# A change to a kernel

A Trainium2 kernel in Tile for eight cores. Each change is traced through the code before it is run; then its result is given, and at the end why.

## The inputs

From the reference program:

~~~python
kernel_name = 'mk_adj_resnorm_d4_adj_r2_918bee'
~~~

The reference program's inputs, by name, type and shape, before any split over the cores:

~~~text
x: bfloat16 [32, 256, 128]
adj: bfloat16 [32, 256, 256]
L0_gnn_W_t: bfloat16 [128, 128]
L0_gnn_b_t: bfloat16 [128]
L0_gnn_W_h: bfloat16 [128, 128]
L0_gnn_theta: bfloat16 [128, 128]
L1_gnn_eps: bfloat16 [1]
L1_gnn_W1: bfloat16 [128, 256]
L1_gnn_b1: bfloat16 [256]
L1_gnn_W2: bfloat16 [256, 128]
L1_gnn_b2: bfloat16 [128]
L2_gnn_w_se: bfloat16 [3, 128]
L2_gnn_b_se: bfloat16 [3]
L2_gnn_conv1_w: bfloat16 [128, 128, 1]
L2_gnn_bn1_g: bfloat16 [128]
L2_gnn_bn1_b: bfloat16 [128]
L2_gnn_bn1_m: bfloat16 [128]
L2_gnn_bn1_v: bfloat16 [128]
L2_gnn_conv2_w: bfloat16 [128, 128, 17]
L2_gnn_bn2_g: bfloat16 [128]
L2_gnn_bn2_b: bfloat16 [128]
L2_gnn_bn2_m: bfloat16 [128]
L2_gnn_bn2_v: bfloat16 [128]
L2_gnn_w_msg: bfloat16 [128, 128]
L2_gnn_b_msg: bfloat16 [128]
L2_gnn_w_ih: bfloat16 [384, 256]
L2_gnn_b_ih: bfloat16 [384]
L2_gnn_w_hh: bfloat16 [384, 128]
L2_gnn_b_hh: bfloat16 [384]
L3_gnn_W_q: bfloat16 [128, 128]
L3_gnn_W_k: bfloat16 [128, 128]
L3_gnn_W_v: bfloat16 [128, 128]
L3_gnn_W_e: bfloat16 [8, 1]
L3_gnn_W_o: bfloat16 [128, 128]
~~~

## The kernel

This version passes the check below.

~~~python
import ml_dtypes
import numpy as np
from concourse import bass, mybir
from concourse.libnrt import ArmIdentity
from concourse.replica_groups import get_dma_mask_from_physical
BF = mybir.dt.bfloat16
F32 = mybir.dt.float32
ACT = mybir.ActivationFunctionType
ALU = mybir.AluOpType
AX = mybir.AxisListType
NBAT = 4
NB = 1
NG = NBAT // NB
W = NB * 256
NBLK = NB * 2
NEG = -1.0e30
LIMIT = 1.0e24
BOUND = 86.0
def input_shard_spec():
    c = ("core_a", "core_b", "hbm")
    return {"x": (c, None, None), "adj": (c, None, None)}
def _consts():
    bf = ml_dtypes.bfloat16
    eye = np.eye(128, dtype=np.float32)
    C = eye - 1.0 / 128
    J = np.full((128, 128), 1.0 / 128, np.float32)
    I3 = 3.0 * eye
    I2 = np.zeros((128, 2, 64), np.float32)
    for k in range(128):
        I2[k, :, k % 64] = 1.0
    pm = np.zeros((128, 2), np.float32)
    for k in range(128):
        pm[k, (k // 16) % 2] = 1.0
    blk = np.kron(np.eye(8, dtype=np.float32), np.ones((16, 16), np.float32))
    big = np.concatenate([eye, C, J, I3, I2.reshape(128, 128), pm, blk], axis=1)
    return big.astype(bf)
def kernel(tc, ins, outs):
    nc = tc.nc
    out = outs[0]
    from contextlib import ExitStack
    es = ExitStack()
    with es:
        const = es.enter_context(tc.tile_pool(name="const", bufs=1))
        wk = es.enter_context(tc.tile_pool(name="wk", bufs=4))
        ps = es.enter_context(tc.tile_pool(name="ps", bufs=4, space=bass.MemoryType.PSUM))
        pS = es.enter_context(tc.tile_pool(name="pS", bufs=4, space=bass.MemoryType.PSUM))
        def ct(shape, dt, name):
            return const.tile(shape, dt, name=name, tag=name)
        turn = {"n": 0, "mix": True}
        def psum(name="p", dt=F32, big=None):
            n = 512 if dt == F32 else 1024
            if big is None:
                turn["n"] += 1
                big = turn["mix"] and turn["n"] % 8 < 4
            if big:
                return pS.tile([128, n], dt, name=name, tag="S")
            return ps.tile([128, n], dt, name=name, tag="p")
        mm = nc.tensor.matmul
        keep = tc.keep_in_program_order
        cst = ct([128, 770], BF, "cst")
        cdram = nc.inline_tensor(_consts(), name="cst_table")
        x_sb = ct([128, NBAT, 2, 128], BF, "x_sb")
        adj_sb = ct([128, NBAT, 512], BF, "adj_sb")
        xr = ins["x"][:, :, :].rearrange("b (p q) d -> p b q d", q=2)
        ar = ins["adj"][:, :, :].rearrange("b (p q) m -> p b (q m)", q=2)
        w_h = ct([128, 128], BF, "w_h")
        w_t = ct([128, 128], BF, "w_t")
        theta = ct([128, 128], BF, "theta")
        btc = ct([128, 1], BF, "btc")
        ld = nc.sync.dma_start
        ldA = nc.scalar.dma_start
        ld(out=adj_sb[:, 0:1], in_=ar[:, 0:1])
        ldA(out=cst[:], in_=cdram[:])
        ldA(out=x_sb[:, 0:2], in_=xr[:, 0:2])
        ld(out=w_t[:], in_=ins["L0_gnn_W_t"][:, :])
        ld(out=theta[:], in_=ins["L0_gnn_theta"][:, :])
        ld(out=adj_sb[:, 1:2], in_=ar[:, 1:2])
        ld(out=w_h[:], in_=ins["L0_gnn_W_h"][:, :])
        ld(out=x_sb[:, 2:4], in_=xr[:, 2:4])
        ld(out=adj_sb[:, 2:4], in_=ar[:, 2:4])
        nc.gpsimd.dma_start(out=btc[:], in_=ins["L0_gnn_b_t"][:].rearrange("(d o) -> d o", o=1))
        every = [ct([128, 8, 256], BF, "every%d" % g) for g in range(NG)]
        chk = ct([128, NBAT], BF, "chk")
        chk1 = ct([1, NBAT], BF, "chk1")
        chk8 = ct([1, 8, NBAT], BF, "chk8")
        okt = ct([1, 1], mybir.dt.int32, "okt")
        mhalf = ct([128, NBAT * 2], F32, "mhalf")
        nc.vector.memset(mhalf[:], -0.5)
        warm = ct([128, 1], F32, "warm")
        nc.scalar.activation(out=warm[:], in_=mhalf[:, 0:1], func=ACT.Exp)
        VR = {}
        rows = ct([32, 128], BF, "rows")
        nc.vector.memset(rows[:], 0.0)
        order = [
            ("L1_gnn_b1", 2), ("L1_gnn_b2", 1),
            ("L2_gnn_bn1_g", 1), ("L2_gnn_bn2_g", 1), ("L2_gnn_bn1_b", 1), ("L2_gnn_bn2_b", 1),
            ("L2_gnn_bn1_m", 1), ("L2_gnn_bn2_m", 1), ("L2_gnn_bn1_v", 1), ("L2_gnn_bn2_v", 1),
            ("L2_gnn_b_ih", 3), ("L2_gnn_b_hh", 3),
        ]
        r = 0
        vec_dmas = []
        for nme, k in order:
            VR[nme] = r
            vec_dmas.append((rows[r:r + k, :], ins[nme][:].rearrange("(k d) -> k d", d=128)))
            r += k
        VR["w_se"] = r
        vec_dmas.append((rows[r:r + 3, :], ins["L2_gnn_w_se"][:, :]))
        w1 = ct([128, 256], BF, "w1")
        w2 = ct([128, 2, 128], BF, "w2")
        eps_b = ct([128, 1], BF, "eps_b")
        c1w = ct([128, 128], BF, "c1w")
        c2w = ct([128, 128, 17], BF, "c2w")
        wmsg = ct([128, 128], BF, "wmsg")
        wih = ct([128, 3, 256], BF, "wih")
        whh = ct([128, 3, 128], BF, "whh")
        wq = ct([128, 128], BF, "wq")
        wkk = ct([128, 128], BF, "wkk")
        wv = ct([128, 128], BF, "wv")
        wo = ct([128, 128], BF, "wo")
        we = ct([128, 8], BF, "we")
        bmsg = ct([128, 128], BF, "bmsg")
        nc.vector.memset(bmsg[:], 0.0)
        for o_, i_ in vec_dmas[:2]:
            ld(out=o_, in_=i_)
        ld(out=c2w[:], in_=ins["L2_gnn_conv2_w"][:, :, :])
        ld(out=w2[:], in_=ins["L1_gnn_W2"][:, :].rearrange("(k p) d -> p k d", p=128))
        ld(out=w1[:], in_=ins["L1_gnn_W1"][:, :])
        ld(out=eps_b[:], in_=ins["L1_gnn_eps"][:].rearrange("(o k) -> o k", o=1).broadcast_to([128, 1]))
        for o_, i_ in vec_dmas[2:]:
            ld(out=o_, in_=i_)
        ld(out=c1w[:], in_=ins["L2_gnn_conv1_w"][:, :, :].rearrange("o i k -> o (i k)"))
        ld(out=wmsg[:], in_=ins["L2_gnn_w_msg"][:, :])
        nc.gpsimd.dma_start(out=wih[:], in_=ins["L2_gnn_w_ih"][:, :].rearrange("(k p) d -> p k d", p=128))
        nc.gpsimd.dma_start(out=whh[:], in_=ins["L2_gnn_w_hh"][:, :].rearrange("(k p) d -> p k d", p=128))
        ld(out=bmsg[0:1, :], in_=ins["L2_gnn_b_msg"][:].rearrange("(o d) -> o d", o=1))
        ld(out=wq[:], in_=ins["L3_gnn_W_q"][:, :])
        ld(out=wkk[:], in_=ins["L3_gnn_W_k"][:, :])
        ld(out=wv[:], in_=ins["L3_gnn_W_v"][:, :])
        ld(out=wo[:], in_=ins["L3_gnn_W_o"][:, :])
        ld(out=we[:], in_=ins["L3_gnn_W_e"][:, :].rearrange("h o -> o h").broadcast_to([128, 8]))
        ident = cst[:, 0:128]
        Cc = cst[:, 128:256]
        Jm = cst[:, 256:384]
        I3 = cst[:, 384:512]
        I2 = cst[:, 512:640]
        pmb = cst[:, 640:642]
        blk = cst[:, 642:770]
        ones = ct([128, 128], BF, "ones")
        nc.vector.memset(ones[:], 1.0)
        h1p = ct([128, NBAT, 272], BF, "h1p")
        nc.vector.memset(h1p[:, :, 0:8], 0.0)
        nc.vector.memset(h1p[:, :, 264:272], 0.0)
        BDv = ct([128, NBAT, 4, 4, 34], BF, "BDv")
        U = ct([128, NBAT * 2, 96], BF, "U")
        nc.vector.memset(U[:], 0.0)
        nc.vector.memset(U[:, :, 11:13], 1.0)
        nc.vector.memset(U[:, :, 41:43], 1.0)
        nc.vector.memset(BDv[:], 0.0)
        nc.vector.memset(BDv[0:64, :, :, :, 16:17], 1.0)
        nc.vector.memset(BDv[64:128, :, :, :, 33:34], 1.0)
        pm = ct([128, 2], F32, "pm")
        nc.vector.tensor_copy(out=pm[:], in_=pmb)
        adjT = ct([128, NBAT, 2, 256], BF, "adjT")
        mskT = ct([128, NBAT, 2, 256], BF, "mskT")
        AM = ct([128, NBAT, 2, 2, 256], BF, "AM")
        xT = ct([128, NBAT * 256], BF, "xT")
        def rsq(dst, src, eps, t=None):
            n = dst.shape[1]
            if t is None:
                t = wk.tile([128, n], F32, name="rq", tag="rq")[:]
            nc.vector.tensor_scalar(out=t, in0=src, scalar1=eps, scalar2=None, op0=ALU.add)
            nc.gpsimd.tensor_tensor(out=dst, in0=t, in1=mhalf[:, 0:n], op=ALU.pow)
        normb = ct([128, NBAT * 2], BF, "normb")
        degs = ct([128, NBAT * 2], F32, "degs")
        xs = ct([128, NBAT * 2, 128], BF, "xs")
        def prep(g):
            b0 = g * NB
            for b in range(b0, b0 + NB):
                tp = psum("adjt", BF)
                for qm in range(2):
                    for qn in range(2):
                        o = (qm * 2 + qn) * 128
                        nc.tensor.transpose(
                            tp[:, o:o + 128],
                            adj_sb[:, b, qn * 256:(qn + 1) * 256].rearrange("p (m q) -> p q m", q=2)[:, qm, :],
                            ident)
                (nc.vector.tensor_copy if b < 2 else nc.scalar.copy)(
                    out=adjT[:, b].rearrange("p q n -> p (q n)"), in_=tp[:, 0:512])
            tp = psum("xt", BF)
            for k in range(NBLK):
                nc.tensor.transpose(tp[:, k * 128:(k + 1) * 128], x_sb[:, b0 + k // 2, k % 2, :], ident)
            nc.scalar.copy(out=xT[:, b0 * 256:b0 * 256 + W], in_=tp[:, 0:W])
            yield
            dp = psum("deg")
            for k in range(NBLK):
                for q in range(2):
                    mm(dp[:, k:k + 1], adjT[:, b0 + k // 2, q, (k % 2) * 128:(k % 2 + 1) * 128], ones[:, 0:1],
                       start=q == 0, stop=q == 1)
            rsq(normb[:, b0 * 2:b0 * 2 + NBLK], dp[:, 0:NBLK], 1e-6, degs[:, b0 * 2:b0 * 2 + NBLK])
            yield
        def prep_mask():
            keep(nc.vector.tensor_scalar(
                out=mskT[:], in0=adjT[:], scalar1=0.0, scalar2=NEG, op0=ALU.is_equal, op1=ALU.mult))
            for h in range(2):
                nc.sync.dma_start(out=AM[0:64, :, :, h, :], in_=adjT[h * 64:(h + 1) * 64])
                nc.sync.dma_start(out=AM[64:128, :, :, h, :], in_=mskT[h * 64:(h + 1) * 64])
        cols = ct([128, 32], F32, "cols")
        hb = ct([128, 8], F32, "hb")
        w_hn = ct([128, 128], BF, "w_hn")
        w2c = ct([128, 2, 128], BF, "w2c")
        I1 = ct([128, 128], BF, "I1")
        b2c = ct([128, 1], F32, "b2c")
        def prep_w0():
            nc.vector.tensor_scalar(out=hb[:, 0:1], in0=btc[:], scalar1=0.5, scalar2=None, op0=ALU.mult)
            nc.vector.tensor_scalar(out=w_hn[:], in0=w_h[:], scalar1=-1.0, scalar2=None, op0=ALU.mult)
        def col(nme, k=0):
            c = VR[nme] + k
            return cols[:, c:c + 1]
        def prep_w1():
            tp = psum("vt", BF)
            nc.tensor.transpose(tp[:, 0:32], rows[:], ident[0:32, 0:32])
            nc.vector.tensor_copy(out=cols[:], in_=tp[:, 0:32])
            sm = wk.tile([128, 2], F32, name="sm", tag="sm")
            keep(nc.vector.tensor_reduce(out=sm[:], in_=w2[:], axis=AX.X, op=ALU.add))
            nc.vector.tensor_scalar(out=sm[:], in0=sm[:], scalar1=1.0 / 128, scalar2=None, op0=ALU.mult)
            for k in range(2):
                nc.vector.tensor_scalar(out=w2c[:, k, :], in0=w2[:, k, :], scalar1=sm[:, k:k + 1], scalar2=None, op0=ALU.subtract)
            e1 = wk.tile([128, 1], F32, name="e1", tag="e1")
            keep(nc.vector.tensor_scalar(out=e1[:], in0=eps_b[:], scalar1=1.0, scalar2=None, op0=ALU.add))
            nc.vector.tensor_scalar(out=I1[:], in0=ident, scalar1=e1[:], scalar2=None, op0=ALU.mult)
            b2b = wk.tile([128, 1], BF, name="b2b", tag="b2b")
            nc.vector.tensor_copy(out=b2b[:], in_=col("L1_gnn_b2"))
            p = psum("b2")
            mm(p[:, 0:1], Cc, b2b[:], start=True, stop=True)
            nc.vector.tensor_copy(out=b2c[:], in_=p[:, 0:1])
        bnv = ct([128, 4], F32, "bnv")
        c1s = ct([128, 128], BF, "c1s")
        c1T = ct([128, 128], BF, "c1T")
        c2T = ct([128, 17, 128], BF, "c2T")
        wmT = ct([128, 128], BF, "wmT")
        wiT = ct([128, 2, 3, 128], BF, "wiT")
        whT = ct([128, 3, 128], BF, "whT")
        seT = ct([128, 3], BF, "seT")
        gb = ct([128, 4], F32, "gb")
        def prep_w2a():
            g_, b_, m_, v_ = (cols[:, VR["L2_gnn_bn1_" + z]:VR["L2_gnn_bn1_" + z] + 2] for z in "gbmv")
            rs = wk.tile([128, 2], F32, name="rs", tag="rs")
            rsq(rs[:], v_, 1e-5)
            nc.vector.tensor_tensor(out=bnv[:, 0:2], in0=rs[:], in1=g_, op=ALU.mult)
            t = wk.tile([128, 2], F32, name="rt", tag="rt")
            nc.vector.tensor_tensor(out=t[:], in0=m_, in1=bnv[:, 0:2], op=ALU.mult)
            nc.vector.tensor_tensor(out=bnv[:, 2:4], in0=b_, in1=t[:], op=ALU.subtract)
            nc.vector.tensor_scalar(out=c1s[:], in0=c1w[:], scalar1=bnv[:, 0:1], scalar2=None, op0=ALU.mult)
            nc.vector.tensor_copy(out=seT[:], in_=cols[:, VR["w_se"]:VR["w_se"] + 3])
            bi, bh = VR["L2_gnn_b_ih"], VR["L2_gnn_b_hh"]
            t = wk.tile([128, 2], F32, name="gt", tag="gt")
            nc.vector.tensor_tensor(out=t[:], in0=cols[:, bi:bi + 2], in1=cols[:, bh:bh + 2], op=ALU.add)
            nc.vector.tensor_scalar(out=gb[:, 0:2], in0=t[:], scalar1=0.5, scalar2=None, op0=ALU.mult)
            nc.vector.tensor_scalar(out=gb[:, 3:4], in0=cols[:, bh + 2:bh + 3], scalar1=0.5, scalar2=None, op0=ALU.mult)
            nc.vector.tensor_tensor(out=gb[:, 2:3], in0=cols[:, bi + 2:bi + 3], in1=gb[:, 3:4], op=ALU.add)
        def tr_into(srcs, dst_flat, scale=None, eng=None):
            n = len(srcs)
            for s in range(0, n, 8):
                m = min(8, n - s)
                tp = psum("wt", BF)
                for k in range(m):
                    nc.tensor.transpose(tp[:, k * 128:(k + 1) * 128], srcs[s + k], ident)
                dst = dst_flat[:, s * 128:(s + m) * 128]
                if scale is not None:
                    nc.scalar.activation(out=dst, in_=tp[:, 0:m * 128], func=ACT.Copy, scale=scale)
                else:
                    (eng or nc.vector.tensor_copy)(out=dst, in_=tp[:, 0:m * 128])
        def prep_w2b():
            tr_into([c1w_s[:] for c1w_s in (c1s,)], c1T[:])
            tr_into([wmsg[:]], wmT[:])
            c2f = c2T[:].rearrange("i t o -> i (t o)")
            for lo in range(0, 17, 4):
                hi = min(17, lo + 4)
                tr_into([c2w[:, :, t] for t in range(lo, hi)], c2f[:, lo * 128:hi * 128])
                yield
            for c in range(2):
                tr_into([wih[:, g, c * 128:(c + 1) * 128] for g in range(3)],
                        wiT[:, c].rearrange("i g o -> i (g o)"))
                yield
            tr_into([whh[:, g, :] for g in range(2)], whT[:, 0:2].rearrange("i g o -> i (g o)"))
            tr_into([whh[:, 2, :]], whT[:, 2], scale=0.5)
            yield
        wqT = ct([128, 128], BF, "wqT")
        wkT = ct([128, 128], BF, "wkT")
        wvT = ct([128, 128], BF, "wvT")
        woT = ct([128, 128], BF, "woT")
        WB = ct([128, 4, 128], BF, "WB")
        wqT0 = ct([128, 128], BF, "wqT0")
        pen = ct([128, 1], F32, "pen")
        eighth = ct([128, 1], F32, "eighth")
        nc.vector.memset(eighth[:], 0.125)
        def prep_w3():
            tr_into([wq[:]], wqT0[:], scale=0.25)
            tr_into([wkk[:]], wkT[:])
            tr_into([wv[:]], wvT[:])
            p = psum("wo")
            mm(p[:, 0:128], wo[:], Cc, start=True, stop=True)
            nc.vector.tensor_copy(out=woT[:], in_=p[:, 0:128])
            yield
            Gs = []
            for w_, nm in ((wqT0, "gq"), (wkT, "gk")):
                p = psum(nm)
                mm(p[:, 0:128], w_[:], w_[:], start=True, stop=True)
                G = wk.tile([128, 128], BF, name=nm, tag=nm)
                nc.vector.tensor_tensor(out=G[:], in0=p[:, 0:128], in1=blk, op=ALU.mult)
                Gs.append(G)
            yield
            p = psum("gt")
            mm(p[:, 0:128], Gs[0][:], Gs[1][:], start=True, stop=True)
            mm(p[:, 128:256], Gs[1][:], Gs[0][:], start=True, stop=True)
            T = wk.tile([128, 256], BF, name="gT", tag="gT")
            nc.scalar.copy(out=T[:], in_=p[:, 0:256])
            yield
            p = psum("gt2")
            mm(p[:, 0:128], T[:, 128:256], T[:, 0:128], start=True, stop=True)
            jT = wk.tile([128, 128], BF, name="jk", tag="jk")
            ssT = wk.tile([128, 1], BF, name="ssT", tag="ssT")
            with nc.allow_low_precision("a bound with margin"):
                nc.scalar.activation(out=jT[:], in_=p[:, 0:128], func=ACT.Square, accum_out=ssT[:])
            yield
            md = wk.tile([128, 2], F32, name="md", tag="md")
            nc.vector.tensor_reduce(out=md[:, 0:1], in_=we[:], axis=AX.X, op=ALU.max, apply_absolute_value=True)
            nc.vector.tensor_reduce(out=md[:, 1:2], in_=degs[:], axis=AX.X, op=ALU.max)
            nc.vector.tensor_tensor(out=md[:, 0:1], in0=md[:, 0:1], in1=md[:, 1:2], op=ALU.mult)
            p = psum("gh")
            mm(p[:, 0:1], blk, ssT[:], start=True, stop=True)
            hs8 = wk.tile([128, 1], F32, name="hs8", tag="hs8")
            nc.vector.tensor_copy(out=hs8[:], in_=p[:, 0:1])
            nc.gpsimd.tensor_tensor(out=hs8[:], in0=hs8[:], in1=eighth[:], op=ALU.pow)
            yield
            nc.vector.scalar_tensor_tensor(out=hs8[:], in0=hs8[:], scalar=128.0, in1=md[:, 0:1],
                                           op0=ALU.mult, op1=ALU.add)
            okp = wk.tile([128, 1], BF, name="okp", tag="okp")
            nc.vector.tensor_scalar(out=okp[:], in0=hs8[:], scalar1=BOUND, scalar2=None, op0=ALU.is_le)
            yield
            p = psum("ga")
            mm(p[:, 0:1], ones[:], okp[:], start=True, stop=True)
            fl = wk.tile([128, 1], F32, name="fl", tag="fl")
            nc.vector.tensor_scalar(out=fl[:], in0=p[:, 0:1], scalar1=127.5, scalar2=None, op0=ALU.is_ge)
            nc.vector.tensor_scalar(out=pen[:], in0=fl[:], scalar1=-1.0e30, scalar2=1.0e30, op0=ALU.mult, op1=ALU.add)
            nc.vector.tensor_scalar(out=wqT[:], in0=wqT0[:], scalar1=fl[:], scalar2=None, op0=ALU.mult)
            wes = wk.tile([128, 8], BF, name="wes", tag="wes")
            nc.vector.tensor_scalar(out=wes[:], in0=we[:], scalar1=fl[:], scalar2=None, op0=ALU.mult)
            yield
            nc.gpsimd.tensor_tensor(
                out=WB[0:64].rearrange("k g (a j) -> k g a j", a=2),
                in0=I2[0:64].rearrange("k (a j) -> k a j", a=2).unsqueeze(1).broadcast_to([64, 4, 2, 64]),
                in1=wes[0:64].rearrange("k (g a) -> k g a", a=2).unsqueeze(3).broadcast_to([64, 4, 2, 64]),
                op=ALU.mult)
            nc.gpsimd.tensor_copy(out=WB[64:128], in_=I2[64:128].unsqueeze(1).broadcast_to([64, 4, 128]))
        def bslice(g):
            return range(g * NB, (g + 1) * NB)
        def lnN(c_ps, dst, nm):
            ss = wt([128, NBLK], F32, "ss" + nm)
            junk = wt([128, 128], BF, "jk")
            for k in range(NBLK):
                nc.scalar.activation(out=junk[:], in_=c_ps[:, k * 128:(k + 1) * 128], func=ACT.Square,
                                     scale=float(128 ** -0.5), accum_out=ss[:, k:k + 1])
            yield
            rs = wt([128, NBLK], F32, "rsn")
            rsq(rs[:], ss[:], 1e-5)
            yield
            nc.vector.tensor_tensor(
                out=dst, in0=c_ps[:, 0:W].rearrange("p (k d) -> p k d", d=128),
                in1=rs[:].unsqueeze(2).broadcast_to([128, NBLK, 128]), op=ALU.mult)
        st = {}
        def wt(shape, dt, nm):
            return wk.tile(shape, dt, name=nm, tag=nm)
        def rowscale(rs):
            rb = psum("rb")
            for k in range(NBLK):
                mm(rb[:, k * 128:(k + 1) * 128], rs[:, k:k + 1].broadcast_to([128, 128]), ident, start=True, stop=True)
            return rb
        def L0(g):
            b0 = g * NB
            gs = slice(b0 * 256, b0 * 256 + W)
            nc.vector.tensor_tensor(
                out=xs[:, b0 * 2:b0 * 2 + NBLK, :], in0=x_sb[:, b0:b0 + NB].rearrange("p b q d -> p (b q) d"),
                in1=normb[:, b0 * 2:b0 * 2 + NBLK].unsqueeze(2).broadcast_to([128, NBLK, 128]), op=ALU.mult)
            nrm = wt([128, W], F32, "nrm")
            yield
            nbp = rowscale(normb[:, b0 * 2:b0 * 2 + NBLK])
            nc.scalar.copy(out=nrm[:], in_=nbp[:, 0:W])
            ap_ = psum("agg")
            for i, b in enumerate(bslice(g)):
                for q in range(2):
                    mm(ap_[:, i * 256:(i + 1) * 256], xs[:, b * 2 + q, :], adjT[:, b, q, :], start=q == 0, stop=q == 1)
            yield
            hs = wt([128, W], BF, "hs")
            nc.vector.tensor_tensor(out=hs[:], in0=ap_[:, 0:W], in1=nrm[:], op=ALU.mult)
            yield
            lg = psum("lg")
            mm(lg[:, 0:W], w_t[:], xT[:, gs], start=True, stop=True)
            t = wt([128, W], BF, "t0")
            nc.scalar.activation(out=t[:], in_=lg[:, 0:W], func=ACT.Tanh, scale=0.5, bias=hb[:, 0:1])
            yield
            gt = wt([128, W], BF, "g0")
            nc.vector.tensor_scalar(out=gt[:], in0=t[:], scalar1=0.5, scalar2=0.5, op0=ALU.mult, op1=ALU.add)
            yield
            het = psum("het")
            mm(het[:, 0:W], w_h[:], xT[:, gs], start=True, stop=True)
            Q = psum("Q")
            mm(Q[:, 0:W], w_hn[:], xT[:, gs], start=True, stop=False)
            mm(Q[:, 0:W], theta[:], hs[:], start=False, stop=True)
            yield
            u = wt([128, W], BF, "u0")
            nc.vector.tensor_tensor(out=u[:], in0=Q[:, 0:W], in1=gt[:], op=ALU.mult)
            yield
            o = wt([128, W], BF, "o0")
            nc.vector.tensor_tensor(out=o[:], in0=het[:, 0:W], in1=u[:], op=ALU.add)
            yield
            rl = wt([128, W], BF, "rl")
            nc.scalar.activation(out=rl[:], in_=o[:], func=ACT.Relu, scale=-1.0)
            ex = wt([128, W], BF, "ex")
            nc.scalar.activation(out=ex[:], in_=rl[:], func=ACT.Exp, scale=-1.0)
            xo = wt([128, W], BF, "xo")
            nc.gpsimd.tensor_tensor(out=xo[:], in0=xT[:, gs], in1=o[:], op=ALU.add)
            yield
            c = psum("c0")
            for k in range(NBLK):
                s = slice(k * 128, (k + 1) * 128)
                for j, tt in enumerate((xo, rl, ex)):
                    mm(c[:, s], tt[:, s], Cc, start=j == 0, stop=j == 2)
            x1 = wt([128, NBLK, 128], BF, "x1")
            yield
            yield from lnN(c, x1[:], "0")
            st["x1", g] = x1
            yield
        def lnT(c, x_out, bias, eps, nm):
            sq = wt([128, W], BF, "sq")
            nc.scalar.activation(out=sq[:], in_=c[:, 0:W], func=ACT.Square, bias=bias if bias is not None else 0.0)
            csb = wt([128, W], BF, "csb")
            if bias is None:
                nc.scalar.copy(out=csb[:], in_=c[:, 0:W])
            else:
                nc.scalar.activation(out=csb[:], in_=c[:, 0:W], func=ACT.Identity, bias=bias)
            yield
            vp = psum("var")
            for k in range(NBLK):
                mm(vp[:, k:k + 1], sq[:, k * 128:(k + 1) * 128], Jm[:, 0:1], start=True, stop=True)
            rs = wt([128, NBLK], BF, "rsT")
            yield
            rsq(rs[:], vp[:, 0:NBLK], eps)
            yield
            rb = rowscale(rs)
            yield
            nc.vector.tensor_tensor(out=x_out, in0=rb[:, 0:W], in1=csb[:], op=ALU.mult)
        def L1(g):
            x1 = st["x1", g]
            hp = psum("h1")
            first = True
            for i, b in enumerate(bslice(g)):
                cs = slice(i * 256, (i + 1) * 256)
                mm(hp[:, cs], x1[:, i * 2, :], adjT[:, b, 0, :], start=first, stop=False, skip_group_check=True)
                first = False
                mm(hp[:, cs], x1[:, i * 2 + 1, :], adjT[:, b, 1, :], start=False, stop=False, skip_group_check=True)
                for q in range(2):
                    k = i * 2 + q
                    mm(hp[:, k * 128:(k + 1) * 128], x1[:, k, :], I1[:], start=False, stop=True, skip_group_check=True)
            yield
            hT = wt([128, W], BF, "hT")
            nc.scalar.copy(out=hT[:], in_=hp[:, 0:W])
            yield
            uT = wt([128, 2, W], BF, "uT")
            for k in range(2):
                up = psum("u1")
                mm(up[:, 0:W], w1[:, k * 128:(k + 1) * 128], hT[:], start=True, stop=True)
                if k == 0:
                    nc.scalar.activation(out=uT[:, k, :], in_=up[:, 0:W], func=ACT.Relu, bias=col("L1_gnn_b1", k))
                else:
                    nc.vector.tensor_scalar(out=uT[:, k, :], in0=up[:, 0:W], scalar1=col("L1_gnn_b1", k), scalar2=0.0,
                                            op0=ALU.add, op1=ALU.max)
            yield
            c = psum("c1")
            mm(c[:, 0:W], w2c[:, 0, :], uT[:, 0, :], start=True, stop=False, skip_group_check=True)
            mm(c[:, 0:W], w2c[:, 1, :], uT[:, 1, :], start=False, stop=False, skip_group_check=True)
            for k in range(NBLK):
                mm(c[:, k * 128:(k + 1) * 128], x1[:, k, :], ident, start=False, stop=True, skip_group_check=True)
            x2 = wt([128, W], BF, "x2T")
            yield from lnT(c, x2[:], b2c[:], 1e-5, "1")
            st["x2", g] = x2
            yield
        def L2(g):
            b0 = g * NB
            x2 = st["x2", g]
            p = psum("cv1")
            mm(p[:, 0:W], c1T[:], x2[:], start=True, stop=True)
            nc.scalar.activation(
                out=h1p[:, b0:b0 + NB, 8:264].rearrange("c b (p q) -> c b q p", q=2),
                in_=p[:, 0:W].rearrange("c (b q p) -> c b q p", b=NB, q=2),
                func=ACT.Relu, bias=bnv[:, 2:3])
            k0 = b0 * 2
            sp = psum("s")
            for k in range(NBLK):
                mm(sp[:, k * 3:k * 3 + 3], x2[:, k * 128:(k + 1) * 128], seT[:], start=True, stop=True)
            yield
            spv = sp[:, 0:NBLK * 3].rearrange("p (k c) -> p k c", c=3)
            Ug = U[:, k0:k0 + NBLK, :]
            def two(c0, step, w):
                return Ug[:, :, c0:c0 + 2 * step].rearrange("p k (r c) -> p k r c", r=2)[:, :, :, 0:w]
            qh = wt([128, NBLK], F32, "qh")
            nc.scalar.copy(out=two(32, 6, 3), in_=spv.unsqueeze(2).broadcast_to([128, NBLK, 2, 3]))
            jq = wt([128, 3], F32, "jq")
            for k in range(NBLK):
                nc.scalar.activation(out=jq[:], in_=spv[:, k, :], func=ACT.Square, scale=float(0.5 ** 0.5),
                                     accum_out=qh[:, k:k + 1])
            yield
            nc.vector.tensor_tensor(out=Ug[:, :, 35:38], in0=spv, in1=Ug[:, :, 32:35], op=ALU.subtract)
            nc.vector.tensor_scalar(out=two(0, 3, 3), in0=Ug[:, :, 32:35].unsqueeze(2).broadcast_to([128, NBLK, 2, 3]),
                                    scalar1=-1.0, scalar2=None, op0=ALU.mult)
            nc.vector.tensor_copy(out=two(9, 34, 1), in_=qh[:].unsqueeze(2).unsqueeze(3).broadcast_to([128, NBLK, 2, 1]))
            nc.vector.tensor_scalar(out=Ug[:, :, 6:9], in0=Ug[:, :, 35:38], scalar1=-1.0, scalar2=None, op0=ALU.mult)
            nc.vector.tensor_tensor(out=two(10, 34, 1), in0=qh[:].unsqueeze(2).unsqueeze(3).broadcast_to([128, NBLK, 2, 1]),
                                    in1=two(9, 34, 1), op=ALU.subtract)
            yield
            cvp = psum("cv2")
            for t in range(17):
                mm(cvp[:, 0:W], c2T[:, t, :], h1p[:, b0:b0 + NB, t:t + 256], start=t == 0, stop=t == 16)
            yield
            tp = psum("ut", BF)
            for k in range(NBLK):
                nc.tensor.transpose(tp[0:64, k * 128:(k + 1) * 128], Ug[:, k, 0:64], ident)
            yield
            LT = wt([16, W], BF, "LT")
            RT = wt([16, W], BF, "RT")
            nc.vector.tensor_copy(out=LT[:], in_=tp[0:16, 0:W])
            nc.scalar.copy(out=RT[:], in_=tp[32:48, 0:W])
            yield
            A = wt([128, NB, 2, 256], BF, "A")
            for i in range(NB):
                dp = psum("dist")
                for q in range(2):
                    k = i * 2 + q
                    mm(dp[:, q * 256:(q + 1) * 256], LT[:, k * 128:(k + 1) * 128], RT[:, i * 256:(i + 1) * 256],
                       start=True, stop=True)
                nc.scalar.activation(out=A[:, i].rearrange("p q n -> p (q n)"), in_=dp[:, 0:512], func=ACT.Exp, scale=-2.0)
                nc.vector.tensor_tensor(out=A[:, i], in0=A[:, i], in1=adjT[:, b0 + i], op=ALU.mult)
            yield
            mp = psum("msg")
            for k in range(NBLK):
                s = slice(k * 128, (k + 1) * 128)
                mm(mp[:, s], x2[:, s], wmT[:], start=True, stop=False)
                mm(mp[:, s], ones[:], bmsg[:], start=False, stop=True)
            yield
            msg = wt([128, NBLK, 128], BF, "msg")
            nc.vector.tensor_scalar(out=msg[:].rearrange("p k d -> p (k d)"), in0=mp[:, 0:W], scalar1=0.0, scalar2=None, op0=ALU.max)
            yield
            yield
            xc0 = wt([128, W], BF, "xc0")
            if True:
                for i in range(NB):
                    cs = slice(i * 256, (i + 1) * 256)
                    nc.vector.scalar_tensor_tensor(
                        out=xc0[:, cs].rearrange("c (q p) -> c q p", q=2),
                        in0=cvp[:, cs].rearrange("c (p q) -> c q p", q=2),
                        scalar=bnv[:, 1:2], in1=x2[:, cs].rearrange("c (q p) -> c q p", q=2),
                        op0=ALU.mult, op1=ALU.add)
            xc = wt([128, W], BF, "xc")
            nc.vector.tensor_scalar(out=xc[:], in0=xc0[:], scalar1=bnv[:, 3:4], scalar2=0.0, op0=ALU.add, op1=ALU.max)
            yield
            np_ = psum("nmp")
            for i in range(NB):
                for q in range(2):
                    mm(np_[:, i * 256:(i + 1) * 256], msg[:, i * 2 + q, :], A[:, i, q, :], start=q == 0, stop=q == 1)
            yield
            xn = wt([128, W], BF, "xn")
            nc.vector.tensor_copy(out=xn[:], in_=np_[:, 0:W])
            def gate(gi, with_h, with_i):
                p = psum("g%d" % gi)
                terms = []
                if with_h:
                    terms.append((whT[:, gi, :], x2))
                if with_i:
                    terms += [(wiT[:, 0, gi, :], xc), (wiT[:, 1, gi, :], xn)]
                for j, (w_, x_) in enumerate(terms):
                    mm(p[:, 0:W], w_, x_[:], start=j == 0, stop=j == len(terms) - 1)
                return p
            yield
            pr = gate(0, True, True)
            yield
            tr = wt([128, W], BF, "tr")
            nc.scalar.activation(out=tr[:], in_=pr[:, 0:W], func=ACT.Tanh, scale=0.5, bias=gb[:, 0:1])
            yield
            ph = gate(2, True, False)
            yield
            v = wt([128, W], F32, "vv")
            nc.vector.scalar_tensor_tensor(out=v[:], in0=ph[:, 0:W], scalar=gb[:, 3:4], in1=tr[:], op0=ALU.add, op1=ALU.mult)
            yield
            pn = gate(2, True, True)
            yield
            w_ = wt([128, W], F32, "ww")
            nc.vector.tensor_tensor(out=w_[:], in0=pn[:, 0:W], in1=v[:], op=ALU.add)
            yield
            nn = wt([128, W], BF, "nn")
            nc.scalar.activation(out=nn[:], in_=w_[:], func=ACT.Tanh, bias=gb[:, 2:3])
            yield
            df = wt([128, W], BF, "df")
            nc.vector.tensor_tensor(out=df[:], in0=x2[:], in1=nn[:], op=ALU.subtract)
            pz = gate(1, True, True)
            tz = wt([128, W], BF, "tz")
            nc.scalar.activation(out=tz[:], in_=pz[:, 0:W], func=ACT.Tanh, scale=0.5, bias=gb[:, 1:2])
            yield
            f2 = wt([128, W], BF, "f2")
            nc.vector.tensor_tensor(out=f2[:], in0=tz[:], in1=df[:], op=ALU.mult)
            yield
            c = psum("c2")
            mm(c[:, 0:W], I3, x2[:], start=True, stop=False)
            mm(c[:, 0:W], Cc, nn[:], start=False, stop=False)
            mm(c[:, 0:W], Cc, f2[:], start=False, stop=True)
            x3 = wt([128, W], BF, "x3T")
            yield from lnT(c, x3[:], None, 4e-5, "2")
            st["x3", g] = x3
            yield
        def project(g, x3, Ob):
            tp = psum("ot", BF)
            for k in range(NBLK):
                nc.tensor.transpose(tp[:, k * 128:(k + 1) * 128], Ob[:, k, :], ident)
            yield
            OT = wt([128, W], BF, "OT")
            nc.vector.tensor_copy(out=OT[:], in_=tp[:, 0:W])
            yield
            c = psum("c3")
            for k in range(NBLK):
                s = slice(k * 128, (k + 1) * 128)
                mm(c[:, s], OT[:, s], woT[:], start=True, stop=False)
                mm(c[:, s], x3[:, s], ident, start=False, stop=True)
            yield
            yield from lnN(c, y_of(g), "3")
        def L3(g):
            b0 = g * NB
            x3 = st["x3", g]
            qp = psum("q")
            mm(qp[:, 0:W], wqT[:], x3[:], start=True, stop=True)
            yield
            qT = wt([128, W], BF, "qT")
            nc.vector.tensor_copy(out=qT[:], in_=qp[:, 0:W])
            yield
            kp = psum("k")
            mm(kp[:, 0:W], wkT[:], x3[:], start=True, stop=True)
            BDk = wt([128, NB * 4, 2, 64], BF, "BDk")
            yield
            for a in range(2):
                nc.vector.tensor_scalar(
                    out=BDk[:, :, a, :], in0=kp[:, 0:W].rearrange("p (k j) -> p k j", j=64),
                    scalar1=pm[:, a:a + 1], scalar2=None, op0=ALU.mult)
            yield
            vp = psum("v")
            for k in range(NBLK):
                s = slice(k * 128, (k + 1) * 128)
                mm(vp[:, s], x3[:, s], wvT[:], start=True, stop=True)
            for h in range(2):
                for a in range(2):
                    nc.vector.tensor_copy(
                        out=BDv[a * 64:(a + 1) * 64, b0:b0 + NB, :, :, a * 17:a * 17 + 16]
                        .rearrange("p b (q h) g d -> p h (b q) g d", h=2)[:, h],
                        in_=vp[h * 64:(h + 1) * 64, 0:W].rearrange("p (k g a d) -> p a k g d", a=2, g=4, d=16)[:, a])
            yield
            Ob = wt([128, NBLK, 128], BF, "Ob")
            for i, b in enumerate(bslice(g)):
                op_ = psum("o")
                first = True
                pend = None
                def pv(u):
                    nonlocal first
                    PT, qj = u
                    for gx in range(4):
                        for qi in range(2):
                            for h in range(2):
                                mm(op_[:, (qi * 4 + gx) * 34:(qi * 4 + gx) * 34 + 34],
                                   PT[:, gx, h, qi * 128:(qi + 1) * 128],
                                   BDv[:, b, qj * 2 + h, gx, :],
                                   start=first, stop=(qj == 1 and h == 1), skip_group_check=True)
                                first = False
                for qj in range(2):
                    PT = wt([128, 4, 2, 256], BF, "PT")
                    for gp in range(2):
                        S = [psum("S%d" % gg, big=True) for gg in range(2)]
                        for gg in range(2):
                            mm(S[gg][:], WB[:, gp * 2 + gg, :], AM[:, b, qj].rearrange("p h n -> p (h n)"),
                               start=True, stop=False, skip_group_check=True)
                        for h in range(2):
                            for gg in range(2):
                                gx = gp * 2 + gg
                                ks = slice(gx * 32, gx * 32 + 32)
                                mm(S[gg][:, h * 256:(h + 1) * 256],
                                   BDk[ks, i * 4 + qj * 2 + h].rearrange("p a j -> p (a j)"),
                                   qT[ks, i * 256:(i + 1) * 256],
                                   start=False, stop=True, skip_group_check=True, tile_position=(gx * 32, 0))
                        for gg in range(2):
                            nc.scalar.activation(out=PT[:, gp * 2 + gg].rearrange("p h n -> p (h n)"), in_=S[gg][:],
                                                 func=ACT.Exp)
                        if gp == 0:
                            yield
                    yield
                    if pend is not None:
                        pv(pend)
                        yield
                    pend = (PT, qj)
                yield
                pv(pend)
                yield
                ov = op_[:, 0:272].rearrange("p (a d) -> p a d", d=17)
                rc = wt([128, 16, 1], F32, "rc")
                nc.vector.reciprocal(out=rc[:], in_=ov[:, :, 16:17])
                lr = wt([128, 16, 1], F32, "lr")
                nc.vector.scalar_tensor_tensor(
                    out=lr[:], in0=rc[:], scalar=1.0, in1=ov[:, :, 16:17], op0=ALU.mult, op1=ALU.add,
                    accum_out=chk[:, b:b + 1])
                if b == NBAT - 1:
                    agree()
                nc.vector.tensor_tensor(
                    out=Ob[:, i * 2:(i + 1) * 2, :].rearrange("p q (h d) -> p (q h) d", d=16),
                    in0=ov[:, :, 0:16], in1=rc[:].broadcast_to([128, 16, 16]), op=ALU.mult)
            yield
            yield from project(g, x3, Ob)
            yield
        def slow_L3():
            hm = wt([128, 8], F32, "hm")
            nc.vector.tensor_reduce(out=hm[:], in_=ident.rearrange("p (h d) -> p h d", d=16), axis=AX.X, op=ALU.add)
            wef = wt([128, 8], F32, "wef")
            nc.vector.tensor_copy(out=wef[:], in_=we[:])
            for b in range(NBAT):
                x3 = st["x3", b]
                qT = wt([128, 256], BF, "qT")
                kT = wt([128, 256], BF, "kT")
                for w_, d_ in ((wqT0, qT), (wkT, kT)):
                    p = psum("qk")
                    mm(p[:, 0:256], w_[:], x3[:], start=True, stop=True)
                    nc.vector.tensor_copy(out=d_[:], in_=p[:, 0:256])
                vN = wt([128, 2, 128], BF, "vN")
                p = psum("v")
                for k in range(2):
                    mm(p[:, k * 128:(k + 1) * 128], x3[:, k * 128:(k + 1) * 128], wvT[:], start=True, stop=True)
                nc.vector.tensor_copy(out=vN[:].rearrange("p k d -> p (k d)"), in_=p[:, 0:256])
                Ob = wt([128, 2, 128], BF, "Ob")
                adjN = [adj_sb[:, b, qi * 256:(qi + 1) * 256].rearrange("p (m q) -> p q m", q=2) for qi in range(2)]
                neg = wt([128, 2, 2, 128], F32, "neg")
                for qi in range(2):
                    nc.vector.tensor_scalar(out=neg[:, qi], in0=adjN[qi], scalar1=0.0, scalar2=NEG,
                                            op0=ALU.is_equal, op1=ALU.mult)
                for h in range(8):
                    kh = wt([128, 256], BF, "kh")
                    nc.vector.tensor_scalar(out=kh[:], in0=kT[:], scalar1=hm[:, h:h + 1], scalar2=None, op0=ALU.mult)
                    for qi in range(2):
                        p = psum("S")
                        mm(p[:, 0:256], qT[:, qi * 128:(qi + 1) * 128], kh[:], start=True, stop=True)
                        sc = wt([128, 2, 128], F32, "sc")
                        nc.vector.scalar_tensor_tensor(
                            out=sc[:], in0=adjN[qi], scalar=wef[:, h:h + 1],
                            in1=p[:, 0:256].rearrange("p (q m) -> p q m", q=2), op0=ALU.mult, op1=ALU.add)
                        nc.vector.tensor_tensor(out=sc[:], in0=sc[:], in1=neg[:, qi], op=ALU.add)
                        mx = wt([128, 1], F32, "mx")
                        nc.vector.tensor_reduce(out=mx[:], in_=sc[:], axis=AX.XY, op=ALU.max)
                        nc.vector.tensor_scalar(out=mx[:], in0=mx[:], scalar1=-1.0, scalar2=None, op0=ALU.mult)
                        P = wt([128, 256], BF, "P")
                        l = wt([128, 1], F32, "l")
                        nc.scalar.activation(out=P[:], in_=sc[:].rearrange("p q m -> p (q m)"), func=ACT.Exp,
                                             bias=mx[:], accum_out=l[:])
                        nc.vector.reciprocal(out=l[:], in_=l[:])
                        tp = psum("PT", BF)
                        for k in range(2):
                            nc.tensor.transpose(tp[:, k * 128:(k + 1) * 128], P[:, k * 128:(k + 1) * 128], ident)
                        PTs = wt([128, 2, 128], BF, "PTs")
                        nc.vector.tensor_copy(out=PTs[:].rearrange("p k m -> p (k m)"), in_=tp[:, 0:256])
                        o = psum("o")
                        for k in range(2):
                            mm(o[:, 0:16], PTs[:, k, :], vN[:, k, h * 16:(h + 1) * 16], start=k == 0, stop=k == 1)
                        nc.vector.tensor_scalar(out=Ob[:, qi, h * 16:(h + 1) * 16], in0=o[:, 0:16], scalar1=l[:],
                                                scalar2=None, op0=ALU.mult)
                for _ in project(b, x3, Ob):
                    pass
        y_sb = ct([128, NBAT * 256], BF, "y_sb")
        def y_of(b):
            return y_sb[:, b * 256:(b + 1) * 256].rearrange("p (k d) -> p k d", d=128)
        orr = out[:, :, :].rearrange("(r b) (p q) d -> p r b (q d)", b=NBAT, q=2)
        link = {}
        place = {a.logical: a.pa for a in (ArmIdentity(k, n=128) for k in range(128))}
        def send(g):
            cc = link["cc"]
            nc.sync.dma_start(out=orr[:, 0:1, g, :], in_=y_sb[:, g * 256:(g + 1) * 256].unsqueeze(1))
            for arm in tc.SwitchCoreId([mybir.EngineType.Pool, mybir.EngineType.SP], n=128):
                rank = arm.logical % 8
                if rank == 0:
                    cc.wait_entry_barrier(synchronizes=[every[g][:]])
                    total = sum(mask(arm.logical + r).bit_count() for r in range(1, 8))
                    cc.wait_inc(cc.sems[g], total, acquire=[every[g][:]])
                    nc.sync.dma_start(out=orr[:, 1:8, g, :], in_=every[g][:, 1:8, :])
                else:
                    to = place[arm.logical - rank]
                    cc.remote_dma(every[g][:, rank, :], y_sb[:, g * 256:(g + 1) * 256], remote_sem=cc.sems[g],
                                  pid=to.pnc, routing_id=to.rid, dma_engine_mask=mask(arm.logical))
        def mask(logical):
            return get_dma_mask_from_physical(place[logical].phys, place[logical - logical % 8].phys)
        def resend(g):
            cc = link["cc"]
            inc = cc.remote_dma_broadcast_einops(every[g][:], y_sb[:, g * 256:(g + 1) * 256],
                                                 remote_sem=cc.sems[g], repeat="R p f -> S p R f")
            cc.wait_inc(cc.sems[g], inc, acquire=[every[g][:]])
            nc.sync.dma_start(out=orr[:, :, g, :], in_=every[g][:])
        def agree():
            cc = link["cc"]
            fp = psum("fp")
            mm(fp[0:1, 0:NBAT], ones[:, 0:1], chk[:], start=True, stop=True)
            nc.vector.tensor_scalar(out=chk1[:], in0=fp[0:1, 0:NBAT], scalar1=pen[0:1, :], scalar2=None, op0=ALU.add)
            inc = cc.remote_dma_broadcast_einops(chk8[:], chk1[:], remote_sem=cc.sems[NG], repeat="R p f -> S p R f")
            cc.wait_inc(cc.sems[NG], inc, acquire=[chk8[:]])
            tot = wt([1, 1], F32, "tot")
            nc.vector.tensor_reduce(out=tot[:], in_=chk8[:], axis=AX.XY, op=ALU.add)
            nc.vector.tensor_scalar(out=okt[:], in0=tot[:], scalar1=LIMIT, scalar2=None, op0=ALU.is_le)
        def thread(g):
            yield from prep(g)
            if g == 0:
                prep_w0()
            yield from L0(g)
            yield from L1(g)
            yield from L2(g)
            yield from L3(g)
            send(g)
        def weights():
            prep_w1()
            yield
            prep_w2a()
            yield
            yield from prep_w2b()
            yield from prep_w3()
            yield
            prep_mask()
        ths = [thread(g) for g in range(NG)]
        wth = weights()
        E = mybir.EngineType
        START = (0, 1, 2, 3)
        JOINT = 26
        LAG = (0, 3, 6, 9)
        WSTART = 10
        ev = []
        for g in range(NG):
            for k in range(120):
                ev.append((k + START[g] + (0 if k < JOINT else LAG[g]), g))
        for k in range(20):
            ev.append((WSTART + k, 9))
        ev.sort()
        def run(lo, hi):
            for t, g in ev:
                if lo <= t < hi:
                    turn["mix"] = t < MIX
                    next(wth if g == 9 else ths[g], None)
        REGION = 0
        MIX = 44
        with tc.collective(replica_groups=[list(range(8))], shared_outs=[e[:] for e in every] + [chk8[:]], sems=NG + 1) as cc:
            link["cc"] = cc
            with tc.manual_schedule(engines={E.PE, E.DVE, E.Activation, E.Pool}):
                run(0, REGION)
            run(REGION, 1000)
        turn["mix"] = False
        ok = nc.values_load(okt[0:1, 0:1], min_val=0, max_val=1)
        with tc.If(ok == 0):
            slow_L3()
            with tc.collective(replica_groups=[list(range(8))], shared_outs=[e[:] for e in every], sems=NG) as cc:
                link["cc"] = cc
                for g in range(NG):
                    resend(g)
~~~

## The check

Each version is built for the chip and then run in the instruction-level simulator with its race detector on. The run must end, and the outputs must be finite and agree with the reference within bounds. A version can fail by a data race, a semaphore race, a deadlock, NaN or inf, wrong values, a read of memory that it has not written, or a refusal by the build. The simulator fills memory that was never written with NaN and refuses most reads of bytes that still belong to an earlier tile. Tile gives a tile its slot at its first write; tiles of one tag take their slots in the order in which the code first writes them, while other ready work may be reordered; a deadlock over slots is found when the kernel is built. The race detector takes semaphore waits and drains, with what follows from them, as order. Queue order serves between TensorE's matmuls and transposes, except in the row-tile case below; on another engine it does not order a compute instruction's write after an earlier compute instruction's read, whatever the distance. It also counts as data races, when nothing orders them, two engines on one PSUM bank and 32-partition quadrant, reads included; two matmuls from different row tiles of one tiling mode into one bank and quadrant; and two Pool instructions in which different Q7 cores both read or both write the same 16 partitions, the cores being counted from each operand's start partition. A wait on an engine's compute instruction covers its earlier compute instructions. Most reads of SBUF or PSUM bytes last written under another tensor's name are refused, padding included.

## Change 1, to the kernel above

~~~diff
--- before.py
+++ after.py
@@ -678,23 +678,21 @@
                                 first = False
                 for qj in range(2):
                     PT = wt([128, 4, 2, 256], BF, "PT")
-                    for gp in range(2):
-                        S = [psum("S%d" % gg, big=True) for gg in range(2)]
-                        for gg in range(2):
-                            mm(S[gg][:], WB[:, gp * 2 + gg, :], AM[:, b, qj].rearrange("p h n -> p (h n)"),
-                               start=True, stop=False, skip_group_check=True)
-                        for h in range(2):
-                            for gg in range(2):
-                                gx = gp * 2 + gg
-                                ks = slice(gx * 32, gx * 32 + 32)
-                                mm(S[gg][:, h * 256:(h + 1) * 256],
-                                   BDk[ks, i * 4 + qj * 2 + h].rearrange("p a j -> p (a j)"),
-                                   qT[ks, i * 256:(i + 1) * 256],
-                                   start=False, stop=True, skip_group_check=True, tile_position=(gx * 32, 0))
-                        for gg in range(2):
-                            nc.scalar.activation(out=PT[:, gp * 2 + gg].rearrange("p h n -> p (h n)"), in_=S[gg][:],
-                                                 func=ACT.Exp)
-                        if gp == 0:
+                    for h in range(2):
+                        S = [psum("S%d" % gp, big=True) for gp in range(2)]
+                        for gx in range(4):
+                            mm(S[gx // 2][:, gx % 2 * 256:gx % 2 * 256 + 256], WB[:, gx, :], AM[:, b, qj, h, :],
+                               start=gx % 2 == 0, stop=False, skip_group_check=True)
+                        for gx in (0, 2, 1, 3):
+                            ks = slice(gx * 32, gx * 32 + 32)
+                            mm(S[gx // 2][:, gx % 2 * 256:gx % 2 * 256 + 256],
+                               BDk[ks, i * 4 + qj * 2 + h].rearrange("p a j -> p (a j)"),
+                               qT[ks, i * 256:(i + 1) * 256],
+                               start=False, stop=True, skip_group_check=True, tile_position=(gx * 32, 0))
+                        for gp in range(2):
+                            nc.scalar.activation(out=PT[:, gp * 2:gp * 2 + 2, h, :],
+                                                 in_=S[gp][:].rearrange("p (g n) -> p g n", g=2), func=ACT.Exp)
+                        if h == 0:
                             yield
                     yield
                     if pend is not None:
~~~

### Trace

1. The diff has one hunk, in `L3`, inside `for qj in range(2)`.
 - The loop `for gp in range(2)` becomes `for h in range(2)`. Each trip still takes two tiles, `S0` and `S1`, of PSUM tag `"S"` in pool `pS` (4 slots, one bank each).
 - The mask matmuls become four of 256 columns, with stationary `WB[:, gx, :]` and moving `AM[:, b, qj, h, :]`. The target is `S[gx // 2][:, gx % 2 * 256:gx % 2 * 256 + 256]`, with `start=gx % 2 == 0`.
 - The score matmuls run in the order `(0, 2, 1, 3)` with the same K=32 operands and the same `tile_position=(gx * 32, 0)`. They now target the half bank of `S[gx // 2]`.
 - The Exp writes `PT[:, gp * 2:gp * 2 + 2, h, :]` from the whole tile `S[gp]`.
 - The inner yield now depends on `h == 0`.

2. Slots of tag `"S"`. Each trip makes two tiles, and two trips per `qj` give four, as before. `S[0]` is first written by the mask matmul of gx=0 and `S[1]` by that of gx=2, so first writes follow code order. Each tile has one reader, its Exp, which depends only on matmuls traced before it. Could a slot cycle arise? The tile after the fourth needs one of the slots freed by its holder's Exp, and none of the four tiles' Exps needs anything later, so there is no cycle. `psum` with `big=True` does not touch `turn["n"]`, and the number of calls is unchanged, so the other tiles' pools do not shift.

3. Shapes. `AM` is `[128, NBAT, 2, 2, 256]`, so `AM[:, b, qj, h, :]` is `[128, 256]`. `WB[:, gx, :]` is `[128, 128]`. The output slice is 256 fp32 columns: bytes 0–1023 of the bank for even gx and 1024–2047 for odd gx. Each output stays in one bank. `PT` is `[128, 4, 2, 256]`, so the Exp output is `[128, 2, 256]` with a 512-element step, and `S[gp][:].rearrange("p (g n) -> p g n", g=2)` is `[128, 2, 256]` too. The Exp reads fp32 in PSUM and writes bf16 in SBUF, which is legal on ScalarE.

4. Accumulation bits. Is `start=False` for gx=1 a mistake? On `S[0]`, the mask matmul of gx=0 has start=True; it clears the bits over the whole 2 KiB bank on all four quadrants and sets those of columns 0–255. The mask matmul of gx=1 follows on TensorE with start=False, finds columns 256–511 clear and overwrites them. The score matmuls of gx=0 and gx=1 then find their bits set and add. The Trainium skill's PSUM page describes this idiom: first_mm only on the first matmul in the bank, with the groups on disjoint columns. `S[1]` works the same way with gx=2 and 3. The numbers are right if the instructions land in order.

5. Layout against the reader. At h=0, gp=0, the Exp writes `PT[:, 0:2, 0, :]`, whose g=0 comes from columns 0–255 (gx=0) and g=1 from columns 256–511 (gx=1). At h=1, gp=1, it writes `PT[:, 2:4, 1, :]` from gx=2 and 3. `pv` reads `PT[:, gx, h, qi * 128:(qi + 1) * 128]`. After h=0 and h=1 all eight (gx, h) blocks are filled, each with its own head pair and key half, because the stationary index `i * 4 + qj * 2 + h` uses the same h. Every byte `pv` reads has been written under `PT`.

6. Row tiles of the score matmuls. The operands are `BDk[ks, ...]` and `qT[ks, ...]` with `ks = slice(gx * 32, gx * 32 + 32)`, so K=32. The stationary has 2 × 64 = 128 columns, so the output covers partitions 0–127, all four quadrants. First trip, b=0, qj=0, h=0:
 - gx=0: row tile 0, `S[0]` columns 0–255.
 - gx=2: row tile 64, `S[1]` columns 0–255.
 - gx=1: row tile 32, `S[0]` columns 256–511.
 - gx=3: row tile 96, `S[1]` columns 256–511.
 So row tiles 0 and 32 both write the bank of `S[0]`, and row tiles 64 and 96 both write the bank of `S[1]`.

7. Did the old loop do this? There `S[gg]` with `gx = gp * 2 + gg` gave a bank to one gx only: gp=0 sent row tile 0 to `S[0]` and row tile 32 to `S[1]`, and gp=1 took new tiles. Within a bank, both h halves came from one row tile, so queue order served. The change trades that for one h per bank and two gx per bank.

8. Does anything order gx=0 before gx=1 in `S[0]`? Both are TensorE instructions on one queue. Between them the code issues gx=2, a different row tile into a different bank, with no wait on the completion of gx=0. The order `(0, 2, 1, 3)` puts one instruction between the two writers. The Trainium skill's tensor engine page shows matmuls of different row tiles starting about 4 ns apart and running concurrently, while 256 columns take over 100 ns, so gx=0 is still streaming when gx=1 starts. The interleave therefore does not separate them.

9. Do disjoint columns help? The PSUM page of the Trainium skill states that a different address in the same bank and quadrant still collides, and that two TensorE writes from different row tiles of one tiling mode into one bank and quadrant raise the collision error. Columns 0–255 and 256–511 share that bank in every quadrant. The tile framework gives two TensorE instructions queue order only and adds no semaphore across row tiles, so nothing generated closes this either. The check counts precisely this pair as a data race.

10. Repeats. The middle trip (b=1, qj=1, h=0) pairs tiles 0/32 and 64/96 again, as does the last (b=3, qj=1, h=1): four `b` × two `qj` × two `h` × two banks give 32 such pairs. Full-array matmuls of another thread might fall between some pairs if ready work is reordered, but no line places one there.

11. Remaining places. Exp against matmul on one bank: the Exp depends on all four matmuls of its tile by access tracking, so that order is kept by semaphore. `PT` slots number four, and one more `PT` per `qj` is taken as before. The yield at `h == 0` keeps the count of yields per `qj`. `slow_L3` and the collectives are untouched.

12. Weighing. Space, shapes, bits, slot order and values all close. The one fault is step 6: two row tiles write one PSUM bank and quadrant with only queue order between them. It occurs on the normal path in every batch, and no build rule among the printed lines refuses it earlier. The forecast is a data race report on the `S` tiles, first for gx=0 against gx=1.

Verdict before the run: it fails with a data race (chance of passing: 4 in 100).

### Result

The version failed with a data race.

~~~text
concourse.bass_interp.WorkerRaceCondition: Worker process crashed during simulation: 1 (exit code 1), 2 (exit code 1), 3 (exit code 1), 4 (exit code 1), 5 (exit code 1), 6 (exit code 1), 7 (exit code 1), 8 (exit code 1)
Worker 1 raised bass_rust.PsumBankConflict: PSUM bank conflict (core 0): PE WRITE(S0_1204) and the earlier PE WRITE(S0_1204) both use PSUM bank 4, partitions 0-31, and nothing orders them: the earlier instruction is PE instruction #760 and engine PE is only synchronized with PE instructions through #738. PSUM collision: two Tensor Engine matmuls from different row tiles (stationary operands at SBUF partitions 0 and 32, tiling mode 32x128) write the same PSUM bank quadrant (partitions 0-127 and 0-127) without ordering. The PE array runs different row tiles of one tiling mode concurrently; on tr [cut]
Prior Instruction I-1210 :  PE Matmult out=[dt.float32@S0_1204_set:[[512, 128], [1, 256]]] in=[dt.bfloat16@qT_1145_set:[[256, 32], [1, 256]], dt.bfloat16@BDk_1162_set:[[512, 32], [1, 128]]] start_tensor_calc=False stop_tensor_calc=True tile_size=(32, 128) tile_position=(0, 0) ldweights=False  layer=timed_kernel
Current Instruction I-1212 :  PE Matmult out=[dt.float32@S0_1204_set+256:[[512, 128], [1, 256]]] in=[dt.bfloat16@qT_1145_set+8192:[[256, 32], [1, 256]], dt.bfloat16@BDk_1162_set+16384:[[512, 32], [1, 128]]] start_tensor_calc=False stop_tensor_calc=True tile_size=(32, 128) tile_position=(32, 0) ldweights=False  update:S[PE_88]+=3 layer=timed_kernel
Prior Instruction Traceback:
File "kernel.py", line 856, in kernel
run(REGION, 1000)
File "kernel.py", line 849, in run
next(wth if g == 9 else ths[g], None)
File "kernel.py", line 820, in thread
yield from L3(g)
File "kernel.py", line 688, in L3
~~~

## Trying a fix

Steps 6 and 8 found it: I-1210 and I-1212 are the gx=0 and gx=1 score matmuls, row tiles 0 and 32, both in S0_1204 (bank 4). `S1` pairs 64 and 96 likewise. Each row tile needs its own bank; the `h` loop can stay.

~~~diff
--- before.py
+++ after.py
@@ -680,17 +680,18 @@
                     PT = wt([128, 4, 2, 256], BF, "PT")
                     for h in range(2):
-                        S = [psum("S%d" % gp, big=True) for gp in range(2)]
-                        for gx in range(4):
-                            mm(S[gx // 2][:, gx % 2 * 256:gx % 2 * 256 + 256], WB[:, gx, :], AM[:, b, qj, h, :],
-                               start=gx % 2 == 0, stop=False, skip_group_check=True)
-                        for gx in (0, 2, 1, 3):
-                            ks = slice(gx * 32, gx * 32 + 32)
-                            mm(S[gx // 2][:, gx % 2 * 256:gx % 2 * 256 + 256],
-                               BDk[ks, i * 4 + qj * 2 + h].rearrange("p a j -> p (a j)"),
-                               qT[ks, i * 256:(i + 1) * 256],
-                               start=False, stop=True, skip_group_check=True, tile_position=(gx * 32, 0))
                         for gp in range(2):
-                            nc.scalar.activation(out=PT[:, gp * 2:gp * 2 + 2, h, :],
-                                                 in_=S[gp][:].rearrange("p (g n) -> p g n", g=2), func=ACT.Exp)
+                            S = [psum("S%d" % gg, big=True) for gg in range(2)]
+                            for gg in range(2):
+                                mm(S[gg][:, 0:256], WB[:, gp * 2 + gg, :], AM[:, b, qj, h, :],
+                                   start=True, stop=False, skip_group_check=True)
+                            for gg in range(2):
+                                gx = gp * 2 + gg
+                                ks = slice(gx * 32, gx * 32 + 32)
+                                mm(S[gg][:, 0:256],
+                                   BDk[ks, i * 4 + qj * 2 + h].rearrange("p a j -> p (a j)"),
+                                   qT[ks, i * 256:(i + 1) * 256],
+                                   start=False, stop=True, skip_group_check=True, tile_position=(gx * 32, 0))
+                            for gg in range(2):
+                                nc.scalar.activation(out=PT[:, gp * 2 + gg, h, :], in_=S[gg][:, 0:256], func=ACT.Exp)
                         if h == 0:
                             yield
~~~

Each `S` tile now receives one mask matmul and one score matmul of a single row tile, and reuse of its slot waits for its Exp. Tiles of tag `"S"` rise from four to eight per `qj`, yet only two are opened before their readers, as in the passing kernel. All eight blocks of `PT` are filled. The remaining risk is a changed schedule with the other threads' tiles in `pS`; it looks small. Chance of passing: 92 in 100.

The patched version passed the check.

The pass confirms that one row tile per `S` tile cures the fault, with no wait written between row tiles (Tile's own waits for reuse of the `S` slots remain); the patched version was not run on a chip. It keeps the `h` trips and 256-column masks, but gives up the shared bank and the Exp over two gx: eight Exps per `qj` instead of four. "Each row tile needs its own bank" is too strong: row tiles may share a bank if a wait orders their writes.

## Why change 1 failed

The rule is on the Trainium skill's PSUM page: TensorE writes from different row tiles of one tiling mode may not be in flight in one bank and quadrant, and queue order does not separate them. Before the change, each `S[gg]` took score matmuls of a single gx. A chip would be harmed: that page measured error 1004 for such pairs at four or more fp32 columns; these write 256.

The trace in hindsight. The forecast was right. Steps 6 to 9 decided it and hold: the row tile of each gx, the shared bank, the missing wait and the failure of disjoint columns to help. Recounted: 4 × 2 × 2 × 2 gives the 32 pairs of step 10, and 256 / 2.4 GHz is about 107 ns.

The failing run stopped before any output was compared. The patched version's pass bears out that filling `PT` by `h` serves `pv`, but it does not test the accumulation bits of step 4, because no `S` tile holds two gx any more. It also leaves the two-gx Exp of step 5 untested. Step 10 left open whether other threads' matmuls fall between some pairs; that does not matter for the reported pair.

To carry over. When a change regroups row-tiled matmuls, list the row tiles of one tiling mode that write each PSUM bank and quadrant; disjoint columns, or a matmul of another row tile issued between two of them, do not order them.
